# A change to a kernel

A Trainium2 kernel in Tile for eight cores. Each change is traced through the code before it is run; then its result is given, and at the end why.

## The inputs

From the reference program:

~~~python
kernel_name = 'mk_vit_tower_cls_d1_tok_img256_r4_f965d7'
~~~

The reference program's inputs, by name, type and shape, before any split over the cores:

~~~text
x: bfloat16 [32, 64, 64, 3]
cls_tok: bfloat16 [1, 1, 64]
L0_tok_fc0_w: bfloat16 [3, 32]
L0_tok_fc0_b: bfloat16 [32]
L0_tok_sw0: bfloat16 [32, 32, 20, 20]
L0_tok_cw0: bfloat16 [32, 32]
L0_tok_cb0: bfloat16 [32]
L0_tok_sw1: bfloat16 [32, 32, 20, 20]
L0_tok_cw1: bfloat16 [32, 32]
L0_tok_cb1: bfloat16 [32]
L0_tok_sw2: bfloat16 [32, 32, 20, 20]
L0_tok_cw2: bfloat16 [32, 32]
L0_tok_cb2: bfloat16 [32]
L0_tok_sw3: bfloat16 [32, 32, 20, 20]
L0_tok_cw3: bfloat16 [32, 32]
L0_tok_cb3: bfloat16 [32]
L0_tok_fc1_w: bfloat16 [32, 64]
L0_tok_fc1_b: bfloat16 [64]
L0_tok_fc2_w: bfloat16 [64, 1]
L0_tok_fc2_b: bfloat16 [1]
L0_attn_w_qkv: bfloat16 [64, 192]
L0_attn_b_qkv: bfloat16 [192]
L0_attn_w_proj: bfloat16 [64, 64]
L0_attn_b_proj: bfloat16 [64]
L0_ffn_gate_w: bfloat16 [64, 64]
L0_ffn_lattice_weights: bfloat16 [64, 64, 64]
L0_ffn_out_w: bfloat16 [64, 64]
L0_ffn_out_b: bfloat16 [64]
L0_ffn_ln_g: bfloat16 [64]
L0_ffn_ln_b: bfloat16 [64]
~~~

## The kernel

This version passes the check below.

~~~python
import numpy as np
from concourse import mybir
AF = mybir.ActivationFunctionType
ALU = mybir.AluOpType
AX = mybir.AxisListType
BF = mybir.dt.bfloat16
F16 = mybir.dt.float16
F32 = mybir.dt.float32
DBG = None
def input_shard_spec():
    return {"x": (("core_a", "core_b", "hbm"), None, None, None)}
def _tower_consts():
    k = np.arange(20)
    n = np.arange(64)
    C = np.cos(2 * np.pi * np.outer(k, n) / 64)
    S = np.sin(2 * np.pi * np.outer(k, n) / 64)
    kx = 5 * np.arange(4)[None, :] + np.arange(5)[:, None]
    D1 = np.zeros((2, 64, 2, 2, 5, 4))
    E2 = np.zeros((2, 64, 2, 2, 64))
    for e in range(2):
        for s in range(5):
            for q in range(4):
                D1[e, :, e, 0, s, q] = C[kx[s, q]] / 8
                D1[e, :, e, 1, s, q] = -S[kx[s, q]] / 8
                j = e * 32 + s * 4 + q
                for p in range(2):
                    E2[p, j, 0, e, :] = C[kx[s, q]] / 8
                    E2[p, j, 1, e, :] = -S[kx[s, q]] / 8
    D2 = np.zeros((2, 64, 2, 20, 2, 2))
    for p in range(2):
        D2[p, :, 0, :, p, 0] = C.T / 8
        D2[p, :, 0, :, p, 1] = -S.T / 8
        D2[p, :, 1, :, p, 0] = S.T / 8
        D2[p, :, 1, :, p, 1] = C.T / 8
    al = np.full((20, 1), 2.0)
    al[0] = 1.0
    E1 = np.zeros((2, 64, 2, 64))
    for o in range(2):
        v = E1[o, :40].reshape(20, 2, 2, 64)
        v[:, 0, 0] = al * C / 8
        v[:, 0, 1] = al * S / 8
        v[:, 1, 0] = -al * S / 8
        v[:, 1, 1] = al * C / 8
    E1 = E1.reshape(2, 64, 2, 2, 32).transpose(0, 1, 3, 2, 4)
    I = np.eye(128)
    wm = np.zeros((4, 32, 4))
    for g in range(4):
        wm[g, :, g] = 1
    rep = np.zeros((128, 128))
    rep[:32] = np.tile(np.eye(32), (1, 4))
    s12 = np.zeros((128, 16))
    for q in range(4):
        for ch in range(3):
            s12[ch, q * 3 + ch] = 1
            s12[q * 3 + ch, 12 + q] = 1
    parts = [I, D1.reshape(128, 80), D2.reshape(128, 160), wm.reshape(128, 4), s12,
             E1.reshape(128, 128), E2.reshape(128, 256), rep]
    return np.concatenate(parts, 1).astype(np.float16)
def _attn_consts():
    l = np.arange(65)
    band = (np.abs(l[:, None] - l[None, :]) <= 32).astype(np.float32)
    am = np.ones((2, 64, 2, 66))
    am[:, :, 0, :65] = band[1:][None]
    am[:, :, 1, :65] = band[0]
    am[:, 31, 0, 65] = 0
    npad = np.zeros((2, 64, 2))
    npad[:, :, 0] = np.abs(l[1:] - 32)[None]
    npad[:, :, 1] = 32
    qb = np.zeros((4, 32, 2, 32))
    for hh in range(4):
        for hg in range(2):
            qb[hh, :8, hg, hg * 4 + hh] = 1
    sel = np.zeros((4, 32, 128))
    dg = np.zeros((4, 32, 8, 8))
    for b in range(4):
        sel[b, :8, b] = 1
        for h in range(8):
            dg[b, h, h, :] = 1
    parts = [am.reshape(128, 132), npad.reshape(128, 2), qb.reshape(128, 64),
             sel.reshape(128, 128), dg.reshape(128, 64)]
    return np.concatenate(parts, 1).astype(np.float16)
def kernel(tc, ins, outs):
    nc = tc.nc
    PE, DVE, ACT, POOL, SP = nc.tensor, nc.vector, nc.scalar, nc.gpsimd, nc.sync
    def dump(name, ap):
        if DBG is None:
            return
        DBG(nc, name, ap)
    with (
        tc.sbuf_pool(name="cst", bufs=1) as cst,
        tc.sbuf_pool(name="act", bufs=1) as act,
        tc.sbuf_pool(name="wk", bufs=2) as wk,
        tc.psum_pool(name="ps", bufs=4) as psp,
        tc.psum_pool(name="pd", bufs=2) as pdp,
    ):
        rr = [0]
        def single():
            return psp.tile([128, 512], F32, name="one", tag="ps")
        def single16(dt=F16):
            return psp.tile([128, 1024], dt, name="one16", tag="ps")
        def double():
            return pdp.tile([128, 2, 512], F32, name="two", tag="pd")
        def bank():
            rr[0] += 1
            if rr[0] % 3 < 2:
                return single()
            return double()[:, 0]
        def bank16(dt=F16):
            rr[0] += 1
            if rr[0] % 3 < 2:
                return single16(dt)
            return pdp.tile([128, 2048], dt, name="two16", tag="pd")[:, 0:1024]
        evs = [0]
        def warm(n):
            t = single()
            for _ in range(n):
                PE.matmul(t[:], lhsT=wt[:, 0:128], rhs=wt[:], start=True, stop=True)
        def evict(out, in_, eng=None):
            if eng is None:
                evs[0] += 1
                eng = DVE if evs[0] % 2 else ACT
            if eng is ACT:
                ACT.copy(out, in_)
            else:
                eng.tensor_copy(out, in_)
        XW = 2 * 192 + 32
        xraw = cst.tile([128, XW], BF, name="xraw")
        DVE.memset(xraw[:, 384:XW], 0.0)
        tcn = _tower_consts()
        acn = _attn_consts()
        c1d = nc.inline_tensor(tcn, "tower_consts")
        c2d = nc.inline_tensor(acn, "attn_consts")
        c1 = cst.tile([128, tcn.shape[1]], F16, name="c1")
        Wd = [cst.tile([128, 32, 100], BF, name=f"Wd{i}") for i in range(4)]
        def load_w(l, engs):
            for q in range(4):
                engs[q % len(engs)].dma_start(
                    out=Wd[l][32 * q:32 * q + 32],
                    in_=ins[f"L0_tok_sw{l}"][:, :, 5 * q:5 * q + 5, :].rearrange("i o x y -> i o (x y)"))
        RA = cst.tile([3, 32], BF, name="RA")
        RD = cst.tile([2, 32], BF, name="RD")
        RB = cst.tile([3, 32], BF, name="RB")
        RC = cst.tile([2, 64], BF, name="RC")
        b2 = cst.tile([128, 1], BF, name="b2")
        cwn = cst.tile([128, 32], BF, name="cwn")
        fc1n = cst.tile([32, 64], BF, name="fc1n")
        def load_x(e, eng):
            eng.dma_start(out=xraw[64 * e:64 * e + 64, 0:384].rearrange("h (p f) -> h p f", p=2),
                          in_=ins["x"].rearrange("(p e) h w c -> e h p (w c)", e=2)[e])
        msched = tc.manual_schedule()
        msched.__enter__()
        zt = cst.tile([128, 1], F32, name="zt")
        DVE.memset(zt[:], 0.0)
        DVE.memset(xraw[:, 384:XW], 0.0)
        load_x(0, SP)
        ACT.dma_start(out=c1[:, 0:388], in_=c1d[:, 0:388])
        load_x(1, SP)
        load_w(0, [SP])
        wt = cst.tile([128, 512], BF, name="wt")
        DVE.memset(wt[:], 0.0)
        Wr = [cst.tile([128, 5, 5, 4, 32, 4], BF, name=f"Wr{i}") for i in range(2)]
        wz = [t[:].rearrange("p s a b c d -> p s (a b c d)").bitcast(F32) for t in Wr]
        wzh = [t[:].rearrange("p s a b c d -> p s (a b c d)").rearrange("p s (x y) -> p s x y", y=512) for t in Wr]
        def zero(i, s0, s1):
            DVE.tensor_copy(wzh[i][:, s0:s1], wt[:].unsqueeze(1).unsqueeze(1).to_broadcast([128, s1 - s0, 5, 512]))
        zero(0, 0, 2)
        gd = cst.tile([128, 1], F32, name="gd")
        ACT.activation(gd[:], zt[:], AF.Gelu)
        ACT.copy(wz[1][:, 0:2], zt[:].unsqueeze(2).to_broadcast([128, 2, 1280]))
        zero(0, 2, 4)
        POOL.memset(wz[0][:, 4:5], 0.0)
        POOL.dma_start(out=RA[0:3, :], in_=ins["L0_tok_fc0_w"][:, :])
        POOL.dma_start(out=cwn[0:32, :], in_=ins["L0_tok_cw0"][:, :])
        POOL.dma_start(out=RD[0:1, :], in_=ins["L0_tok_fc0_b"][:].unsqueeze(0))
        POOL.dma_start(out=RD[1:2, :], in_=ins["L0_tok_cb0"][:].unsqueeze(0))
        for l in range(1, 4):
            SP.dma_start(out=cwn[32 * l:32 * l + 32, :], in_=ins[f"L0_tok_cw{l}"][:, :])
            SP.dma_start(out=RB[l - 1:l, :], in_=ins[f"L0_tok_cb{l}"][:].unsqueeze(0))
        SP.dma_start(out=c1[:, 388:900], in_=c1d[:, 388:900])
        load_w(1, [SP])
        SP.dma_start(out=fc1n[:], in_=ins["L0_tok_fc1_w"][:, :])
        SP.dma_start(out=RC[0:1, :], in_=ins["L0_tok_fc1_b"][:].unsqueeze(0))
        SP.dma_start(out=RC[1:2, :], in_=ins["L0_tok_fc2_w"].rearrange("a b -> b a"))
        SP.dma_start(out=b2[:], in_=ins["L0_tok_fc2_b"][:].unsqueeze(0).to_broadcast([128, 1]))
        ident = c1[:, 0:128]
        D1 = c1[:, 128:208]
        D2 = c1[:, 208:368].rearrange("p (r n) -> p r n", r=2)
        wm4 = c1[:, 368:372]
        s12 = c1[0:3, 372:384]
        m12 = c1[0:12, 384:388]
        E1 = c1[:, 388:516].rearrange("p (a n) -> p a n", a=2)
        E2 = c1[:, 516:772].rearrange("p (r n) -> p r n", r=2)
        rep = c1[0:32, 772:900]
        idq = ident.rearrange("p (q a o) -> p q a o", q=4, a=2)
        c2 = cst.tile([128, acn.shape[1]], F16, name="c2")
        wqkv = cst.tile([65, 192], BF, name="wqkv")
        wproj = cst.tile([65, 64], BF, name="wproj")
        gwn = cst.tile([64, 64], BF, name="gwn")
        own = cst.tile([64, 64], BF, name="own")
        oww = cst.tile([128, 64], BF, name="oww")
        obb = cst.tile([128, 64], BF, name="obb")
        Wl = cst.tile([128, 32, 64], BF, name="Wl")
        lng = cst.tile([128, 64], BF, name="lng")
        lnb = cst.tile([128, 64], BF, name="lnb")
        clsb = cst.tile([128, 64], BF, name="clsb")
        load_w(2, [SP])
        SP.dma_start(out=c2[:], in_=c2d[:, :])
        SP.dma_start(out=wqkv[0:64, :], in_=ins["L0_attn_w_qkv"][:, :])
        SP.dma_start(out=wqkv[64:65, :], in_=ins["L0_attn_b_qkv"][:].unsqueeze(0))
        SP.dma_start(out=wproj[0:64, :], in_=ins["L0_attn_w_proj"][:, :])
        SP.dma_start(out=wproj[64:65, :], in_=ins["L0_attn_b_proj"][:].unsqueeze(0))
        SP.dma_start(out=gwn[:], in_=ins["L0_ffn_gate_w"][:, :])
        SP.dma_start(out=own[:], in_=ins["L0_ffn_out_w"][:, :])
        SP.dma_start(out=obb[:], in_=ins["L0_ffn_out_b"][:].unsqueeze(0).to_broadcast([128, 64]))
        SP.dma_start(out=lng[:], in_=ins["L0_ffn_ln_g"][:].unsqueeze(0).to_broadcast([128, 64]))
        SP.dma_start(out=lnb[:], in_=ins["L0_ffn_ln_b"][:].unsqueeze(0).to_broadcast([128, 64]))
        DVE.memset(clsb[:], 0.0)
        SP.dma_start(out=clsb[0:4, :], in_=ins["cls_tok"][0].to_broadcast([4, 64]))
        load_w(3, [SP])
        SP.dma_start(out=Wl[:], in_=ins["L0_ffn_lattice_weights"][:].rearrange("(c e) d o -> (e d) c o", e=2))
        xD = [act.tile([128, 2, 16, 128], F16, name=f"xD{i}") for i in range(2)]
        xB = act.tile([128, 16, 2, 64, 2], F16, name="xB")
        Ysb = act.tile([128, 80, 32], F16, name="Ysb")
        xf = act.tile([128, 5, 28, 8], F16, name="xf")
        Gsb = act.tile([128, 5, 4, 64], F16, name="Gsb")
        Gt = act.tile([128, 32, 128], F16, name="Gt")
        X2 = act.tile([128, 2, 64, 32], F16, name="X2")
        xc = act.tile([128, 8, 128], BF, name="xc")
        F0T = cst.tile([128, 4, 4, 32], F16, name="F0T")
        POOL.memset(F0T[:].rearrange("p a b c -> p (a b c)").bitcast(F32), 0.0)
        POOL.memset(xf[:, :, 20:28], 0.0)
        POOL.memset(Gsb[:].rearrange("p a b c -> p (a b c)").bitcast(F32), 0.0)
        POOL.memset(Gt[:].rearrange("p a b -> p (a b)").bitcast(F32), 0.0)
        def fwd2(lhs, rows, dst):
            for s in range(5):
                fs = single()[0:rows, 0:160]
                for e in range(2):
                    for ri in range(2):
                        PE.matmul(fs[:, 80 * e:80 * e + 80], lhsT=lhs(e * 40 + ri * 20 + s * 4), rhs=D2[:, ri, :], start=ri == 0, stop=ri == 1)
                evict(dst[:, s, 0:20].rearrange("p k (e z) -> p k e z", e=2), fs.rearrange("p (e k z) -> p k e z", e=2, k=20))
        def reorder(l, q0, q1, s=None, eng=None):
            sl = slice(0, 5) if s is None else slice(s, s + 1)
            n = 5 if s is None else 1
            for q in range(q0, q1):
                evict(
                    Wr[l % 2][32 * q:32 * q + 32, sl, :, q].rearrange("p s g o j -> p (s g) o j"),
                    Wd[l][32 * q:32 * q + 32, :, 20 * sl.start:20 * sl.start + 20 * n].rearrange("p o (g j) -> p g o j", j=4), eng or DVE)
        idb = cst.tile([128, 128], BF, name="idb")
        DVE.tensor_copy(idb[:], ident)
        warm(6)
        y0 = single()
        for ch in range(3):
            PE.matmul(y0[:, 80 * ch:80 * ch + 80], lhsT=xraw[:, 0:384].rearrange("p (w c) -> p w c", c=3)[:, :, ch], rhs=D1, start=True, stop=True)
        Y0 = act.tile([128, 80, 3], F16, name="Y0")
        DVE.tensor_copy(Y0[:], y0[:, 0:240].rearrange("p (c j) -> p j c", c=3))
        xfc = act.tile([12, 5, 20, 8], F16, name="xfc16")
        fwd2(lambda j: Y0[:, j:j + 4, :], 12, xfc)
        bk = single16(BF)
        for u in range(4):
            for p in range(2):
                for v in range(4):
                    w = 16 * u + 4 * v
                    c0 = p * 192 + w * 3
                    PE.transpose(bk[32 * u:32 * u + 32, (p * 4 + v) * 128:(p * 4 + v + 1) * 128], xraw[:, c0:c0 + 32], idb[:])
        ACT.copy(xc[:].rearrange("p a b -> p (a b)"), bk[:])
        sm = single()
        PE.matmul(sm[0:12, 0:32], lhsT=s12, rhs=RA[0:3, :], start=True, stop=True)
        F0 = cst.tile([12, 4, 32], BF, name="F0")
        DVE.tensor_tensor(out=F0[:], in0=sm[0:12, 0:32].unsqueeze(1).to_broadcast([12, 4, 32]), in1=m12.unsqueeze(2).to_broadcast([12, 4, 32]), op=ALU.mult)
        for s in range(5):
            xs = single()[:, 0:160]
            PE.matmul(xs, lhsT=F0[:].rearrange("p q c -> p (q c)"), rhs=xfc[:, s].rearrange("p a b -> p (a b)"), start=True, stop=True)
            evict(xf[:, s, 0:20].rearrange("p a b -> p (a b)"), xs, ACT)
        cwT = cst.tile([128, 4, 32], F32, name="cwT")
        BD = cst.tile([128, 4, 4, 32], F16, name="BD")
        A = cst.tile([32, 4, 4, 32], F32, name="A")
        bv = cst.tile([128, 12], F32, name="bv")
        r = cst.tile([128, 8], F32, name="r")
        negr = cst.tile([128, 8], F32, name="negr")
        bias = cst.tile([128, 8], F32, name="bias")
        def repl(rows, eng):
            k, n = rows.shape
            rp = cst.tile([k, 128 // n, n], BF, name=f"rp{rows.name}")
            eng.tensor_copy(rp[:], rows[:].unsqueeze(1).to_broadcast([k, 128 // n, n]))
            return rp
        def columns(rp, dst, eng=DVE):
            k = rp.shape[0]
            cb = single()
            PE.matmul(cb[:, 0:k], lhsT=rp[:].rearrange("p a b -> p (a b)"), rhs=idb[0:k, 0:k], start=True, stop=True)
            evict(bv[:, dst:dst + k], cb[:, 0:k], eng)
        def conv_prep(l0, l1, e1=DVE, e2=DVE):
            lo, hi = 32 * l0, 32 * l1
            tcw = single16(BF)
            for g in range(4):
                if l0 == 0:
                    PE.transpose(tcw[32 * g:32 * g + 32, 0:32], cwn[0:32, :], idb[0:32, 0:32])
                else:
                    PE.transpose(tcw[32 * g:32 * g + 32, 0:128], cwn[:], idb[:])
            evict(cwT[:, l0:l1].rearrange("p a b -> p (a b)"), tcw[:, lo:hi], e1)
            for l in range(l0, l1):
                e2.tensor_tensor(out=BD[:, l], in0=cwT[:, l, :].unsqueeze(1).to_broadcast([128, 4, 32]),
                                  in1=wm4.unsqueeze(2).to_broadcast([128, 4, 32]), op=ALU.mult)
        def chain_a(l, eng=DVE):
            eng.tensor_tensor(out=A[:, l], in0=cwT[0:32, l, :].unsqueeze(1).to_broadcast([32, 4, 32]),
                              in1=Wd[l][0:32, :, 0].unsqueeze(1).to_broadcast([32, 4, 32]), op=ALU.add)
        pcs = {}
        def chain_b1(l):
            pcs[l] = pc = single()
            PE.matmul(pc[:, 0:1], lhsT=A[:, l].rearrange("p a b -> p (a b)"), rhs=r[0:32, l:l + 1], start=True, stop=True)
        def chain_b2(l, eng=ACT):
            if eng is DVE:
                DVE.tensor_tensor(out=bias[:, l:l + 1], in0=pcs[l][:, 0:1], in1=bv[:, 4 + l:5 + l], op=ALU.add)
                return
            ACT.activation(bias[:, l:l + 1], pcs[l][:, 0:1], AF.Identity, bias=bv[:, 4 + l:5 + l])
        def chain_b3(l):
            ACT.activation(r[:, l + 1:l + 2], bias[:, l:l + 1], AF.Gelu)
            POOL.tensor_scalar(out=negr[:, l + 1:l + 2], in0=r[:, l + 1:l + 2], scalar1=-1.0, scalar2=0.0, op0=ALU.mult, op1=ALU.add)
        def chain_b(l):
            chain_b1(l)
            chain_b2(l)
            chain_b3(l)
        FC1 = cst.tile([128, 2, 2, 64], BF, name="FC1")
        fc2 = cst.tile([128, 2], F16, name="fc2")
        hc = cst.tile([128, 1], F32, name="hc")
        fc1f = cst.tile([32, 2, 64], F32, name="fc1f")
        r1b = cst.tile([64, 128], F32, name="r1b")
        t_ = cst.tile([128, 2], F32, name="t_")
        def fc_prep_a():
            rp = cst.tile([2, 2, 64], BF, name="rp8")
            DVE.tensor_copy(rp[:], RC[:].unsqueeze(1).to_broadcast([2, 2, 64]))
            for a in range(2):
                DVE.tensor_copy(fc1f[:, a], fc1n[:])
            wv = wm4.rearrange("p (a b) -> p a b", b=2)
            DVE.tensor_tensor(out=t_[:], in0=wv[:, :, 0], in1=wv[:, :, 1], op=ALU.add)
            return rp
        def fc_prep_b0(rp):
            fr = single()
            PE.matmul(fr[:, 0:64], lhsT=rep, rhs=fc1n[:], start=True, stop=True)
            PE.matmul(fr[:, 64:66], lhsT=rp[:].rearrange("p a b -> p (a b)"), rhs=idb[0:2, 0:2], start=True, stop=True)
            for a in range(2):
                DVE.tensor_tensor(out=FC1[:, a], in0=fr[:, 0:64].unsqueeze(1).to_broadcast([128, 2, 64]),
                                  in1=wm4[:, 2 * a:2 * a + 2].unsqueeze(2).to_broadcast([128, 2, 64]), op=ALU.mult)
            DVE.tensor_copy(bv[:, 8:10], fr[:, 64:66])
        def fc_prep_b1():
            fr = single()
            PE.matmul(fr[:, 0:1], lhsT=fc1f[:].rearrange("p a b -> p (a b)"), rhs=r[0:32, 4:5], start=True, stop=True)
            ACT.activation(bias[:, 4:5], fr[:, 0:1], AF.Identity, bias=bv[:, 8:9])
            ACT.activation(r[:, 5:6], bias[:, 4:5], AF.Gelu)
        def fc_prep_b2():
            DVE.tensor_scalar(out=fc2[:], in0=t_[:], scalar1=bv[:, 9:10], scalar2=None, op0=ALU.mult)
            DVE.tensor_scalar(out=negr[:, 5:6], in0=r[:, 5:6], scalar1=-1.0, scalar2=None, op0=ALU.mult)
            DVE.tensor_copy(r1b[:], r[0:64, 5:6].to_broadcast([64, 128]))
        def fc_prep_c():
            pc = single()
            PE.matmul(pc[:, 0:1], lhsT=r1b[:], rhs=bv[0:64, 9:10], start=True, stop=True)
            DVE.tensor_tensor(out=hc[:], in0=pc[:, 0:1], in1=b2[:], op=ALU.add)
        conv0 = cst.tile([128, 4, 128], F16, name="conv0")
        reorder(0, 0, 3)
        for s in range(5):
            reorder(0, 3, 4, s)
        rpA = repl(RA, POOL)
        POOL.memset(wz[1][:, 2:3], 0.0)
        columns(rpA, 0, ACT)
        conv_prep(0, 1, ACT, POOL)
        warm(7)
        F0d = F0T[:].rearrange("p a b c -> p (a b c)")
        for u in range(4):
            POOL.tensor_tensor(out=F0d[:, 160 * u:160 * u + 12].rearrange("p (a b) -> p a b", b=3), in0=bv[:, 0:3].unsqueeze(1).to_broadcast([128, 4, 3]),
                               in1=wm4.unsqueeze(2).to_broadcast([128, 4, 3]), op=ALU.mult)
        rpD = repl(RD, POOL)
        chain_a(0, POOL)
        POOL.memset(wz[1][:, 3:5], 0.0)
        rpB = repl(RB, DVE)
        def prep0a():
            cv0p = single()
            for u in range(4):
                PE.matmul(cv0p[:, 128 * u:128 * u + 128], lhsT=F0T[:, u].rearrange("p a b -> p (a b)"), rhs=BD[:, 0].rearrange("p a b -> p (a b)"), start=True, stop=True)
            ACT.copy(conv0[:].rearrange("p a b -> p (a b)"), cv0p[:])
            columns(rpD, 3, ACT)
            ACT.copy(r[:, 0:1], bv[:, 3:4])
        selE = cst.tile([128, 64, 64], F16, name="selE")
        amask = c2[:, 0:132].rearrange("p (a j) -> p a j", a=2)
        npad = c2[:, 132:134]
        qbm = c2[:, 134:198].rearrange("p (a j) -> p a j", a=2)
        selc = c2[:, 198:326]
        dgm = c2[:, 326:390].rearrange("p (a j) -> p a j", a=8)
        wpad = cst.tile([65, 2, 2, 4, 32], BF, name="wpad")
        negm = cst.tile([128, 2, 66], BF, name="negm")
        npow = cst.tile([128, 3], F32, name="npow")
        xT = cst.tile([65, 4, 65], F16, name="xT")
        va = cst.tile([65, 4, 8, 9], F16, name="va")
        oT = cst.tile([65, 3, 128], F16, name="oT")
        xT2 = cst.tile([128, 384], F16, name="xT2")
        lat = cst.tile([128, 384], F16, name="lat")
        gwT = cst.tile([64, 64], BF, name="gwT")
        h1 = cst.tile([128, 3, 64], F32, name="h1")
        xl = cst.tile([128, 3, 64], F16, name="xl")
        def attn_prep_pool():
            POOL.memset(npow[:], -0.5)
            POOL.memset(wpad[:], 0.0)
            for i in range(2):
                POOL.tensor_copy(wpad[:, i, :, :, 0:8], wqkv[:, 64 * i:64 * i + 64].rearrange("p (a b c) -> p a b c", a=2, b=4))
            POOL.tensor_scalar(out=negm[:], in0=amask, scalar1=-1.0, scalar2=1.0e30, op0=ALU.add, op1=ALU.mult)
            POOL.memset(xT[64:65], 1.0)
            POOL.memset(va[:], 1.0)
            POOL.memset(oT[64:65], 1.0)
            POOL.memset(xT2[:, 260:384], 0.0)
            POOL.memset(lat[:], 0.0)
            POOL.tensor_copy(h1[:, 2], clsb[:])
        def stats(srcs, n0, n1, mv, rs, eps_extra=None):
            st = wk.tile([128, 3, 6], F32, name="st")
            for i in range(n0, n1):
                DVE.bn_stats(st[:, i], srcs[i])
            for i in range(n0, n1):
                DVE.bn_aggr(mv[:, i], st[:, i])
            DVE.tensor_scalar(out=rs[:, n0:n1], in0=mv[:, n0:n1, 1], scalar1=1e-5, scalar2=None, op0=ALU.add)
            POOL.tensor_tensor(out=rs[:, n0:n1], in0=rs[:, n0:n1], in1=npow[:, n0:n1], op=ALU.pow)
        def norm(eng, out, src, i, mv, rs):
            eng.tensor_scalar(out=out, in0=src, scalar1=mv[:, i, 0:1], scalar2=rs[:, i:i + 1], op0=ALU.subtract, op1=ALU.mult)
        mv1 = cst.tile([128, 3, 2], F32, name="mv1")
        rs1 = cst.tile([128, 3], F32, name="rs1")
        def attn_prep_a():
            stats([None, None, h1[:, 2]], 2, 3, mv1, rs1)
        def attn_prep_b():
            tw = single16(BF)
            PE.transpose(tw[0:64, 0:64], gwn[:], idb[0:64, 0:64])
            for g in range(2):
                PE.transpose(tw[64 * g:64 * g + 64, 64:128], own[:], idb[0:64, 0:64])
            DVE.tensor_copy(gwT[:], tw[0:64, 0:64])
            DVE.tensor_copy(oww[:], tw[:, 64:128])
        def attn_prep_b1():
            norm(DVE, xl[:, 2], h1[:, 2], 2, mv1, rs1)
        def attn_prep_c():
            tc_ = single16()
            PE.transpose(tc_[0:64, 0:4], xl[0:4, 2, :], ident[0:4, 0:4])
            DVE.tensor_copy(xT[0:64, :, 0], tc_[0:64, 0:4])
        obs = {}
        def conv(l, u, p):
            if (l, u) not in obs:
                if u == 2:
                    obs[l, u] = [single(), single()]
                else:
                    t = double()
                    obs[l, u] = [t[:, 0], t[:, 1], t]
            ob = obs[l, u][p]
            if l == 0:
                PE.matmul(ob[:], lhsT=conv0[:, u], rhs=xc[:, 4 * p:4 * p + 4, :].rearrange("p a b -> p (a b)"), start=True, stop=False, skip_group_check=True)
            else:
                PE.matmul(ob[:], lhsT=BD[:, l].rearrange("p a b -> p (a b)"), rhs=xD[l % 2][:, p, 4 * u:4 * u + 4, :].rearrange("p a b -> p (a b)"), start=True, stop=False, skip_group_check=True)
        def gtrans(s, engs):
            tb = single16()
            for e in range(2):
                PE.transpose(tb[:, 128 * e:128 * e + 128], Gsb[:, s, 2 * e:2 * e + 2, :].rearrange("p z k -> p (z k)"), ident)
            for p in range(2):
                evict(Gt[64 * p:64 * p + 64].rearrange("k o (z e j) -> k z e j o", z=2, e=2)[:, p, :, 4 * s:4 * s + 4],
                      tb[64 * p:64 * p + 64, 0:256].rearrange("k (e q o) -> k e q o", e=2, q=4), engs[p])
        def gtrans_e(s):
            for e in range(2):
                tb = single16()
                PE.transpose(tb[:, 0:128], Gsb[:, s, 2 * e:2 * e + 2, :].rearrange("p z k -> p (z k)"), ident)
                for p in range(2):
                    evict(Gt[64 * p:64 * p + 64].rearrange("k o (z e j) -> k z e j o", z=2, e=2)[:, p, e, 4 * s:4 * s + 4],
                          tb[64 * p:64 * p + 64, 0:128].rearrange("k (q o) -> k q o", q=4), [DVE, ACT][e])
        def inv_y(hw, oh, h8, eng):
            xb = single()
            for o in range(8):
                PE.matmul(xb[:, o * 64:o * 64 + 64],
                          lhsT=Gt[:, 16 * oh + 8 * h8 + o, :], rhs=E1[:, hw], start=True, stop=True)
            o0 = oh * 16 + h8 * 8
            evict(X2[:, hw, :, o0:o0 + 8], xb[:].rearrange("p (o n) -> p n o", o=8), eng)
        for l in range(4):
            dst = xD[(l + 1) % 2]
            W = Wr[l % 2]
            nr = negr[:, l + 1:l + 2]
            for s in range(5):
                gb = single()
                for g in range(5):
                    for j in range(4):
                        ky = 4 * g + j
                        PE.matmul(gb[:, ky * 8:ky * 8 + 48], lhsT=W[:, s, g, :, :, j].rearrange("p q o -> p (q o)"),
                                  rhs=xf[:, s, ky:ky + 6, :].rearrange("p a b -> p (a b)"), start=True, stop=True)
                evict(Gsb[:, s, :, 0:40].rearrange("p z (k r) -> p z k r", r=2), gb[:, 0:160].rearrange("p (k z r) -> p z k r", z=4, r=2), ACT)
                if s > 0:
                    if s == 4 and l > 0:
                        gtrans_e(3)
                    else:
                        gtrans(s - 1, [DVE, ACT] if l == 3 else [ACT, ACT])
                if l == 1 and s == 3:
                    rp8 = fc_prep_a()
                    attn_prep_b()
                if l in (1, 2) and s == 0:
                    chain_a(l + 1)
                    reorder(l + 1, 0, 3)
                if l > 0 and s == 0:
                    chain_b3(l)
                if l == 3 and s == 0:
                    attn_prep_a()
                if l == 3 and s == 2:
                    fc_prep_b1()
                if l == 3 and s == 3:
                    fc_prep_b2()
                    attn_prep_b1()
                if s == 2 and l in (1, 2):
                    g0 = 64 * (l - 1)
                    POOL.tensor_copy(selE[g0:g0 + 64], ident[g0:g0 + 64, g0:g0 + 64].unsqueeze(2).to_broadcast([64, 64, 64]))
                    if l == 2:
                        attn_prep_pool()
                if l == 0 and s == 0:
                    prep0a()
                if l == 0 and s == 1:
                    chain_b(0)
                    reorder(1, 2, 3, eng=POOL)
                    columns(rpB, 5)
                    conv_prep(1, 4)
                    chain_a(1)
                    reorder(1, 0, 2)
                if l == 0 and s in (1, 2):
                    conv(0, s - 1, 0)
                    conv(0, s - 1, 1)
            gtrans_e(4)
            if l < 3:
                chain_b1(l + 1)
                chain_b2(l + 1, DVE)
            if l == 2:
                fc_prep_b0(rp8)
            inv_y(0, 0, 0, DVE)
            inv_y(0, 0, 1, ACT)
            inv_y(0, 1, 0, DVE)
            inv_y(0, 1, 1, ACT)
            inv_y(1, 0, 0, ACT)
            inv_y(1, 0, 1, DVE)
            def out(u, parts=((0, 1),)):
                for ps in parts:
                    for v in range(4):
                        w0 = (u % 2) * 16 + 4 * v
                        for ri in range(2):
                            for p in ps:
                                PE.matmul(obs[l, u][p][:, 128 * v:128 * v + 128],
                                          lhsT=X2[64 * p:64 * p + 64, u // 2, ri * 32 + w0:ri * 32 + w0 + 4, :].rearrange("p a b -> p (a b)"),
                                          rhs=E2[64 * p:64 * p + 64, ri, :], start=False, stop=ri == 1, skip_group_check=True)
            tmps = {}
            def gelu(u):
                tmps[u] = tmp = wk.tile([128, 2, 512], F32, name="gtmp", bufs=3)
                if u < 2:
                    ACT.activation(tmp[:], obs[l, u][2][:], AF.Gelu, bias=bias[:, l:l + 1])
                else:
                    for p in range(2):
                        ACT.activation(tmp[:, p], obs[l, u][p][:], AF.Gelu, bias=bias[:, l:l + 1])
            def centre(u, p):
                dv = dst[:, p, 4 * u:4 * u + 4, :].rearrange("p b c -> p (b c)")
                if p == 0:
                    POOL.tensor_scalar(out=dv, in0=tmps[u][:, p], scalar1=nr, scalar2=1.0, op0=ALU.add, op1=ALU.mult)
                else:
                    DVE.tensor_scalar(out=dv, in0=tmps[u][:, p], scalar1=nr, scalar2=None, op0=ALU.add)
            def trans(u, ps, eng):
                tb = single16()
                n = len(ps)
                for i, p in enumerate(ps):
                    tv = tb[:, 512 * i:512 * i + 512].rearrange("p (c x k) -> p x c k", c=16, k=2)
                    for v in range(4):
                        PE.transpose(tv[:, 4 * v:4 * v + 4], dst[:, p, u * 4 + v, :], ident)
                evict(xB[:, :, ps[0]:ps[0] + n, 16 * u:16 * u + 16, :].rearrange("p c z x k -> p z c (x k)"),
                      tb[:, 0:512 * n].rearrange("p (z c x) -> p z c x", z=n, c=16), eng)
            out(0)
            gelu(0)
            inv_y(1, 1, 0, DVE)
            inv_y(1, 1, 1, DVE)
            for p in range(2):
                centre(0, p)
            out(1)
            gelu(1)
            centre(1, 0)
            centre(1, 1)
            if l < 3:
                reorder(l + 1, 3, 4)
            for p in range(2):
                conv(l, 2, p)
            out(2)
            gelu(2)
            if l == 3:
                for p in range(2):
                    conv(l, 3, p)
                out(3)
                gelu(3)
                for u in (2, 3):
                    for p in range(2):
                        centre(u, p)
                break
            for p in range(2):
                conv(l, 3, p)
            out(3)
            gelu(3)
            centre(2, 0)
            centre(2, 1)
            trans(0, (0, 1), DVE)
            trans(1, (0, 1), ACT)
            centre(3, 0)
            centre(3, 1)
            trans(2, (0, 1), DVE)
            trans(3, (0,), DVE)
            trans(3, (1,), ACT)
            conv(l + 1, 0, 0)
            conv(l + 1, 0, 1)
            c0 = 0
            for k, n in enumerate((4, 4, 6, 6, 4, 4, 4)):
                yb = single()
                for c in range(n):
                    PE.matmul(yb[:, 80 * c:80 * c + 80], lhsT=xB[:, (c0 + c) // 2, :, :, c % 2].rearrange("p z w -> p (z w)"), rhs=D1, start=True, stop=True)
                evict(Ysb[:, :, c0:c0 + n], yb[:, 0:80 * n].rearrange("p (c j) -> p j c", c=n), [ACT, DVE][k % 2])
                c0 += n
            conv(l + 1, 1, 0)
            conv(l + 1, 1, 1)
            fwd2(lambda j: Ysb[:, j:j + 4, :].rearrange("p a b -> p (a b)"), 128, xf)
        x4 = xD[0]
        ht = single()
        htv = ht[:, 0:128].rearrange("p (z w) -> p z w", z=2)
        g1s = {}
        def fc1(k):
            u, a = k // 2, k % 2
            fb = double()
            for p in range(2):
                PE.matmul(fb[:, p], lhsT=FC1[:, a].rearrange("p a b -> p (a b)"), rhs=x4[:, p, 4 * u:4 * u + 4, :].rearrange("p a b -> p (a b)"), start=True, stop=True)
            tmp = wk.tile([128, 2, 512], F32, name="gtmp", bufs=3)
            g1 = wk.tile([128, 2, 512], F16, name="g1", bufs=3)
            for sl in ([slice(0, 2)] if k < 7 else [slice(0, 1), slice(1, 2)]):
                ACT.activation(tmp[:, sl], fb[:, sl], AF.Gelu, bias=bias[:, 4:5])
                DVE.tensor_scalar(out=g1[:, sl], in0=tmp[:, sl], scalar1=negr[:, 5:6], scalar2=None, op0=ALU.add)
            g1s[k] = g1
        def fc2m(k):
            u, a = k // 2, k % 2
            for p in range(2):
                for v in range(4):
                    w = 16 * u + 4 * v + 2 * a
                    PE.matmul(htv[:, p, w:w + 2], lhsT=g1s[k][:, p, 128 * v:128 * v + 128], rhs=fc2[:], start=True, stop=True, skip_group_check=True)
        fc1(0)
        warm(3)
        fc1(1)
        warm(1)
        fc_prep_c()
        attn_prep_c()
        for k in range(2, 8):
            fc1(k)
            if k > 2:
                fc2m(k - 3)
            warm(1)
        fc2m(5)
        fc2m(6)
        warm(2)
        fc2m(7)
        ACT.activation(gd[:], zt[:], AF.Exp)
        warm(7)
        stats([htv[:, 0], htv[:, 1]], 0, 2, mv1, rs1)
        DVE.tensor_scalar(out=h1[:, 0:2], in0=htv, scalar1=hc[:], scalar2=None, op0=ALU.add)
        tx = single16()
        for p in range(2):
            norm(DVE, xl[:, p], htv[:, p], p, mv1, rs1)
            PE.transpose(tx[0:64, 128 * p:128 * p + 128], xl[:, p, :], ident)
        DVE.tensor_copy(xT[0:64, :, 1:65], tx[0:64, 0:256].rearrange("p (b t) -> p b t", b=4))
        xTf = xT[:].rearrange("p b t -> p (b t)")
        qT = cst.tile([128, 2, 4, 65], F16, name="qT")
        kT = cst.tile([128, 2, 4, 65], F16, name="kT")
        for hg in range(2):
            for i, t in enumerate((qT, kT)):
                pb = double()[:, 0] if i else single()
                PE.matmul(pb[:, 0:260], lhsT=wpad[:, i, hg].rearrange("p a b -> p (a b)"), rhs=xTf, start=True, stop=True)
                evict(t[:, hg].rearrange("p a b -> p (a b)"), pb[:, 0:260], [DVE, ACT][i])
        vb = single()
        for b in range(4):
            PE.matmul(vb[0:65, 64 * b:64 * b + 64], lhsT=xT[:, b, :], rhs=wqkv[:, 128:192], start=True, stop=True)
        ACT.copy(va[:, :, :, 0:8], vb[0:65, 0:256].rearrange("p (b a d) -> p b a d", b=4, a=8))
        QB = cst.tile([128, 2, 4, 32], F16, name="QB")
        for hg in range(2):
            POOL.tensor_tensor(out=QB[:, hg], in0=qT[:, hg, :, 0:1].to_broadcast([128, 4, 32]), in1=qbm[:, hg].unsqueeze(1).to_broadcast([128, 4, 32]), op=ALU.mult)
        sc = float(1.0 / np.sqrt(8.0))
        mx = cst.tile([128, 17], F32, name="mx")
        nb = cst.tile([128, 1], F32, name="nb")
        Pm = Ysb[:].rearrange("p a b -> p (a b)")[:, 0:1122].rearrange("p (a b) -> p a b", b=66)
        PT = cst.tile([65, 17, 128], F16, name="PT")
        Sm = X2[:].rearrange("p a b c -> p (a b c)").bitcast(F32)[:, 0:1056].rearrange("p (a b) -> p a b", b=66)
        sbs = {}
        def scores(hh):
            n = 4 if hh < 4 else 1
            sbs[hh] = sb = single() if hh % 2 == 0 else double()[:, 0]
            PE.matmul(sb[:, 0:66 * n], lhsT=idb[:], rhs=negm[:, hh // 4:hh // 4 + 1, :].to_broadcast([128, n, 66]), start=True, stop=False, skip_group_check=True)
            if hh < 4:
                for p in range(2):
                    for hg in range(2):
                        for e in range(2):
                            PE.matmul(sb[64 * e:64 * e + 64, (p * 2 + hg) * 66:(p * 2 + hg) * 66 + 65],
                                      lhsT=qT[32 * hh:32 * hh + 8, hg, p * 2 + e, 1:65], rhs=kT[32 * hh:32 * hh + 8, hg, p * 2 + e, :],
                                      start=False, stop=True, tile_position=(32 * hh, 64 * e), skip_group_check=True)
            else:
                for b in range(4):
                    for hg in range(2):
                        PE.matmul(sb[32 * b:32 * b + 32, 0:65], lhsT=QB[:, hg, b, :], rhs=kT[:, hg, b, :], start=False, stop=hg == 1, skip_group_check=True)
        def soft(hh):
            n = 4 if hh < 4 else 1
            sl = slice(4 * hh, 4 * hh + n)
            sv = sbs[hh][:, 0:66 * n].rearrange("p (a j) -> p a j", a=n)
            DVE.tensor_reduce(out=mx[:, sl], in_=sv, axis=AX.X, op=ALU.max)
            if hh < 4:
                z = Sm[:, 4 * hh:4 * hh + 4]
                DVE.tensor_tensor(out=z, in0=sv, in1=mx[:, sl].unsqueeze(2).to_broadcast([128, n, 66]), op=ALU.subtract)
                ACT.activation(Pm[:, sl], z, AF.Exp, scale=sc)
            else:
                DVE.tensor_scalar(out=nb[:], in0=mx[:, sl], scalar1=-sc, scalar2=None, op0=ALU.mult)
                ACT.activation(Pm[:, 16], sv[:, 0], AF.Exp, scale=sc, bias=nb[:])
        def ptrans(hh, eng):
            n = 4 if hh < 4 else 1
            tb = single16()
            for i in range(n):
                PE.transpose(tb[0:65, 128 * i:128 * i + 128], Pm[:, 4 * hh + i, 0:65], ident)
            evict(PT[:, 4 * hh:4 * hh + n].rearrange("p a b -> p (a b)"), tb[0:65, 0:128 * n], eng)
        ob = double()[:, 0]
        oc = double()[:, 0]
        obv = ob[:, 0:144].rearrange("p (z g k d) -> p z g k d", z=2, g=2, k=4)
        def av(hh):
            for p in range(2):
                for hg in range(2):
                    for e in range(2):
                        PE.matmul(obv[64 * e:64 * e + 64, p, hg, hh, :], lhsT=PT[:, hh * 4 + p * 2 + hg, 64 * e:64 * e + 64],
                                  rhs=va[:, p * 2 + e, hg * 4 + hh, :], start=True, stop=True, skip_group_check=True)
        for hh in range(5):
            scores(hh)
        for hh in range(3):
            soft(hh)
        ptrans(0, ACT)
        soft(3)
        soft(4)
        ptrans(1, DVE)
        ptrans(2, ACT)
        ptrans(3, DVE)
        av(0)
        av(1)
        ptrans(4, ACT)
        av(2)
        av(3)
        for b in range(4):
            PE.matmul(oc[32 * b:32 * b + 32, 0:72], lhsT=PT[:, 16, 32 * b:32 * b + 32], rhs=va[:, b].rearrange("p a d -> p (a d)"), start=True, stop=True, skip_group_check=True)
        den = cst.tile([128, 17], F32, name="den")
        DVE.scalar_tensor_tensor(out=den[:, 0:16].rearrange("p (z g k) -> p z g k", z=2, g=2), in0=Pm[:, 0:16, 65].rearrange("p (k z g) -> p z g k", k=4, z=2),
                                 scalar=npad[:, 0:1], in1=obv[:, :, :, :, 8], op0=ALU.mult, op1=ALU.add)
        DVE.scalar_tensor_tensor(out=den[:, 16:17], in0=Pm[:, 16, 65:66], scalar=npad[:, 1:2], in1=oc[:, 8:9], op0=ALU.mult, op1=ALU.add)
        DVE.reciprocal(den[:], den[:])
        oM = cst.tile([128, 2, 64], F16, name="oM")
        DVE.tensor_tensor(out=oM[:].rearrange("p z (g d) -> p (z g) d", d=8), in0=ob[:, 0:144].rearrange("p (g d) -> p g d", d=9)[:, :, 0:8],
                          in1=den[:, 0:16].unsqueeze(2).to_broadcast([128, 16, 8]), op=ALU.mult)
        oC = cst.tile([128, 8, 8], F16, name="oC")
        DVE.scalar_tensor_tensor(out=oC[:], in0=oc[:, 0:72].rearrange("p (a d) -> p a d", d=9)[:, :, 0:8], scalar=den[:, 16:17], in1=dgm, op0=ALU.mult, op1=ALU.mult)
        tb = single16()
        for p in range(2):
            PE.transpose(tb[0:64, 128 * p:128 * p + 128], oM[:, p, :], ident)
        DVE.tensor_copy(oT[0:64, 0:2].rearrange("p a b -> p (a b)"), tb[0:64, 0:256])
        tb = single()
        PE.matmul(tb[0:64, 0:128], lhsT=oC[:].rearrange("p a d -> p (a d)"), rhs=selc, start=True, stop=True)
        ACT.copy(oT[0:64, 2, :], tb[0:64, 0:128])
        pr = single()
        for i in range(3):
            PE.matmul(pr[:, 64 * i:64 * i + 64], lhsT=oT[:, i, :], rhs=wproj[:], start=True, stop=True)
        warm(7)
        h2 = cst.tile([128, 3, 64], F32, name="h2")
        DVE.tensor_tensor(out=h2[:], in0=pr[:, 0:192].rearrange("p (a b) -> p a b", a=3), in1=h1[:], op=ALU.add)
        mv2 = cst.tile([128, 3, 2], F32, name="mv2")
        rs2 = cst.tile([128, 3], F32, name="rs2")
        stats([h2[:, 0], h2[:, 1], h2[:, 2]], 0, 3, mv2, rs2)
        x2h = cst.tile([128, 3, 64], F16, name="x2h")
        x2b = cst.tile([128, 3, 64], F32, name="x2b")
        hb = cst.tile([128, 3, 64], F32, name="hb")
        for i in range(3):
            norm([DVE, DVE, POOL][i], x2h[:, i], h2[:, i], i, mv2, rs2)
        tb = single16()
        for i in range(3):
            n = 128 if i < 2 else 4
            for rep in range(2):
                PE.transpose(tb[64 * rep:64 * rep + 64, 128 * i:128 * i + n], x2h[0:n, i, :], ident[0:n, 0:n])
        DVE.tensor_copy(xT2[:, 0:260], tb[:, 0:260])
        for i in range(3):
            norm(POOL, x2b[:, i], h2[:, i], i, mv2, rs2)
        POOL.tensor_tensor(out=x2b[:], in0=x2b[:], in1=obb[:].unsqueeze(1).to_broadcast([128, 3, 64]), op=ALU.add)
        POOL.tensor_tensor(out=hb[:], in0=h2[:], in1=lnb[:].unsqueeze(1).to_broadcast([128, 3, 64]), op=ALU.add)
        warm(1)
        lg = single()
        for i in range(3):
            PE.matmul(lg[:, 64 * i:64 * i + 64], lhsT=xT2[0:64, 128 * i:128 * i + 128], rhs=gwT[:], start=True, stop=True)
        warm(5)
        lgs = cst.tile([128, 3, 64], F32, name="lgs")
        m8 = cst.tile([128, 3, 8], F32, name="m8")
        nm = cst.tile([128, 3], F32, name="nm")
        mr = cst.tile([128, 3, 64], F32, name="mr")
        ex = cst.tile([128, 3, 64], F32, name="ex")
        sS = cst.tile([128, 3, 64], F16, name="sS")
        ssum = cst.tile([128, 3], F32, name="ssum")
        for i in range(3):
            DVE.max(m8[:, i], lg[:, 64 * i:64 * i + 64])
        ACT.copy(lgs[:].rearrange("p a b -> p (a b)"), lg[:, 0:192])
        DVE.tensor_scalar(out=nm[:], in0=m8[:, :, 0], scalar1=-1.0, scalar2=None, op0=ALU.mult)
        for i in range(3):
            ACT.activation(ex[:, i], lgs[:, i], AF.Exp, bias=nm[:, i:i + 1])
        DVE.tensor_copy(m8[:, :, 6:8], m8[:, :, 0:2])
        for i in range(3):
            DVE.match_replace(out=mr[:, i], in_to_replace=m8[:, i], in_values=lgs[:, i], imm_value=-3.0e38)
        for i in range(3):
            DVE.scalar_tensor_tensor(out=sS[:, i], in0=mr[:, i], scalar=-1.0e38, in1=ex[:, i], op0=ALU.is_lt, op1=ALU.mult, accum_out=ssum[:, i:i + 1])
        tb = single16()
        for i in range(3):
            n = 128 if i < 2 else 4
            for rep in range(2):
                PE.transpose(tb[64 * rep:64 * rep + 64, 128 * i:128 * i + n], sS[0:n, i, :], ident[0:n, 0:n])
        warm(1)
        sT = cst.tile([128, 260], F16, name="sT")
        DVE.tensor_copy(sT[:], tb[:, 0:260])
        DVE.reciprocal(ssum[:], ssum[:])
        la = single()
        kinds = "DBDPBDPBDPBDPAEA"
        lag = {"D": 6, "A": 4, "P": 6, "E": 2, "B": 5}
        zt_ = {}
        zs_ = {}
        todo = {}
        for j, k in enumerate(kinds):
            todo.setdefault(j + lag[k], []).append(j)
        nacc = [0]
        xb2 = xT2[:, 0:260].unsqueeze(1).to_broadcast([128, 2, 260])
        zfl = [t[:].rearrange("p s a b c d -> p (s a b c d)").bitcast(F16) for t in Wr]
        def zbuf(i, j):
            return zfl[i][:, 520 * j:520 * j + 520].rearrange("p (h t) -> p h t", h=2)
        def zsel(j):
            k = kinds[j]
            if k in "DA":
                t = double()
                zb = [t[:, 0], t[:, 1]]
            else:
                zb = [single(), single()]
            for h in range(2):
                c = 2 * j + h
                PE.matmul(zb[h][:, 0:260], lhsT=selE[64 * h:64 * h + 64, 2 * c:2 * c + 2, :].rearrange("p a b -> p (a b)"), rhs=sT[64 * h:64 * h + 64, :], start=True, stop=True)
            z = zbuf(0, j)
            if k == "D":
                DVE.tensor_tensor(out=z, in0=t[:, :, 0:260], in1=xb2, op=ALU.mult)
            elif k == "E":
                for h in range(2):
                    DVE.tensor_tensor(out=z[:, h], in0=zb[h][:, 0:260], in1=xb2[:, h], op=ALU.mult)
            else:
                zs_[j] = zs = zbuf(1, j)
                if k == "A":
                    ACT.copy(zs, t[:, :, 0:260])
                else:
                    for h in range(2):
                        ACT.copy(zs[:, h], zb[h][:, 0:260])
            zt_[j] = z
        def zmul(j):
            if kinds[j] in "AB":
                DVE.tensor_tensor(out=zt_[j], in0=zs_[j], in1=xb2, op=ALU.mult)
        def zacc(j):
            for h in range(2):
                PE.matmul(la[64 * h:64 * h + 64, 0:260], lhsT=Wl[:, 2 * j + h, :], rhs=zt_[j][:, h], start=nacc[0] == 0, stop=nacc[0] == 15, skip_group_check=True)
            nacc[0] += 1
        for t_i in range(max(todo) + 1):
            if t_i < 16:
                zsel(t_i)
                if kinds[t_i] == "P":
                    POOL.tensor_tensor(out=zt_[t_i], in0=zs_[t_i], in1=xb2, op=ALU.mult)
            if 1 <= t_i < 17:
                zmul(t_i - 1)
            for j in todo.get(t_i, []):
                zacc(j)
        DVE.tensor_copy(lat[:, 0:128], la[:, 0:128])
        ACT.copy(lat[:, 128:260], la[:, 128:260])
        pr = single()
        for i in range(3):
            PE.matmul(pr[:, 64 * i:64 * i + 64], lhsT=lat[:, 128 * i:128 * i + 128], rhs=oww[:], start=True, stop=True)
        hh_ = cst.tile([128, 3, 64], F32, name="hh_")
        for i in range(3):
            DVE.scalar_tensor_tensor(out=hh_[:, i], in0=pr[:, 64 * i:64 * i + 64], scalar=ssum[:, i:i + 1], in1=x2b[:, i], op0=ALU.mult, op1=ALU.add)
        mv3 = cst.tile([128, 3, 2], F32, name="mv3")
        rs3 = cst.tile([128, 3], F32, name="rs3")
        stats([hh_[:, 0], hh_[:, 1], hh_[:, 2]], 0, 3, mv3, rs3)
        yn = cst.tile([128, 3, 64], F32, name="yn")
        finm = cst.tile([128, 128], BF, name="finm")
        finc = cst.tile([4, 64], BF, name="finc")
        for i in range(3):
            DVE.scalar_tensor_tensor(out=yn[:, i], in0=hh_[:, i], scalar=mv3[:, i, 0:1], in1=lng[:], op0=ALU.subtract, op1=ALU.mult)
        for i in range(3):
            n = 128 if i < 2 else 4
            DVE.scalar_tensor_tensor(out=finm[:, 64 * i:64 * i + 64] if i < 2 else finc[:], in0=yn[0:n, i], scalar=rs3[0:n, i:i + 1], in1=hb[0:n, i], op0=ALU.mult, op1=ALU.add)
        msched.__exit__(None, None, None)
        evm = cst.tile([128, 8, 128], BF, name="evm")
        evc = cst.tile([4, 8, 64], BF, name="evc")
        with tc.collective(replica_groups=[list(range(8))], shared_outs=[evm[:], evc[:]], sems=1) as cc:
            (recv,) = cc.sems
            cc.remote_dma_broadcast_einops(evm[:], finm[:], remote_sem=recv, repeat="R p f -> S p R f")
            cc.remote_dma_broadcast_einops(evc[:], finc[:], remote_sem=recv, repeat="R p f -> S p R f")
            cc.wait_inc(recv, 32, acquire=[evm[:], evc[:]])
        o = outs[0]
        og = o.rearrange("(g e) t d -> e t g d", e=2)
        for e in range(2):
            [SP, ACT][e].dma_start(out=og[e, 1:65], in_=evm[64 * e:64 * e + 64].rearrange("p r (z d) -> p (r z) d", z=2))
        SP.dma_start(out=o.rearrange("(r b) t d -> b t r d", r=8)[:, 0], in_=evc[:])
~~~

## The check

Each version is built for the chip and then run in the instruction-level simulator with its race detector on. The run must end, and the outputs must be finite and agree with the reference within bounds. A version can fail by a data race, a semaphore race, a deadlock, NaN or inf, wrong values, a read of memory that it has not written, or a refusal by the build. The simulator fills memory that was never written with NaN and refuses most reads of bytes that still belong to an earlier tile. Tile gives a tile its slot at its first write; tiles of one tag take their slots in the order in which the code first writes them, while other ready work may be reordered; a deadlock over slots is found when the kernel is built. The race detector takes semaphore waits and drains, with what follows from them, as order. Queue order serves between TensorE's matmuls and transposes, except in the row-tile case below; on another engine it does not order a compute instruction's write after an earlier compute instruction's read, whatever the distance. It also counts as data races, when nothing orders them, two engines on one PSUM bank and 32-partition quadrant, reads included; two matmuls from different row tiles of one tiling mode into one bank and quadrant; and two Pool instructions in which different Q7 cores both read or both write the same 16 partitions, the cores being counted from each operand's start partition. A wait on an engine's compute instruction covers its earlier compute instructions. Most reads of SBUF or PSUM bytes last written under another tensor's name are refused, padding included.

## Change 1, to the kernel above

~~~diff
--- before.py
+++ after.py
@@ -443,7 +443,14 @@
                     t = double()
                     obs[l, u] = [t[:, 0], t[:, 1], t]
             ob = obs[l, u][p]
-            if l == 0:
+            if l == 0 and u >= 2:
+                PE.matmul(ob[:], lhsT=conv0[64:128, u], rhs=xc[64:128, 4 * p:4 * p + 4, :].rearrange("p a b -> p (a b)"), start=True, stop=False, skip_group_check=True)
+            elif l > 0 and u >= 2:
+                for h in range(2):
+                    hs = slice(64 * h, 64 * h + 64)
+                    PE.matmul(ob[hs], lhsT=BD[hs, l, 2 * h:2 * h + 2, :].rearrange("p a b -> p (a b)"),
+                              rhs=xD[l % 2][hs, p, 4 * u:4 * u + 4, :].rearrange("p a b -> p (a b)"), start=True, stop=False, skip_group_check=True)
+            elif l == 0:
                 PE.matmul(ob[:], lhsT=conv0[:, u], rhs=xc[:, 4 * p:4 * p + 4, :].rearrange("p a b -> p (a b)"), start=True, stop=False, skip_group_check=True)
             else:
                 PE.matmul(ob[:], lhsT=BD[:, l].rearrange("p a b -> p (a b)"), rhs=xD[l % 2][:, p, 4 * u:4 * u + 4, :].rearrange("p a b -> p (a b)"), start=True, stop=False, skip_group_check=True)
@@ -481,7 +488,7 @@
                                   rhs=xf[:, s, ky:ky + 6, :].rearrange("p a b -> p (a b)"), start=True, stop=True)
                 evict(Gsb[:, s, :, 0:40].rearrange("p z (k r) -> p z k r", r=2), gb[:, 0:160].rearrange("p (k z r) -> p z k r", z=4, r=2), ACT)
                 if s > 0:
-                    if s == 4 and l > 0:
+                    if s == 4:
                         gtrans_e(3)
                     else:
                         gtrans(s - 1, [DVE, ACT] if l == 3 else [ACT, ACT])
~~~

### Trace

1. Hunks.
 - Hunk 1, first branch: `conv` at `l == 0 and u >= 2` contracts rows 64–127 of `conv0` and `xc` only, writing all 128 partitions of `ob`. Second branch, `l > 0 and u >= 2`: two 64×64 matmuls per `ob`, rows and output partitions 64h..64h+63. These `ob` come from `[single(), single()]` for u=2 (tag `ps`) and `double()` for u=3 (tag `pd`).
 - Hunk 2: at l=0, s=4, `gtrans_e(3)` replaces `gtrans(3, [ACT, ACT])`: two `ps` tiles instead of one, and one evict engine per e.

2. Are the dropped rows at l=0 zero? `F0d[:, 160 * u:160 * u + 12]` fills columns 160u..160u+11. With 128 columns per u, that is local column 32u. `conv0[:, u]` therefore has nonzero rows 32u..32u+11: 64–75 for u=2 and 96–107 for u=3. Both lie inside 64:128, and the rest of `F0T` is zeroed by `POOL.memset(F0T...)`. `xc` is written whole from `bk`. The value is unchanged.

3. Is the l>0 split correct? `BD` is masked by `wm4`, so column group g is nonzero only on rows 32g..32g+31. Groups 2h and 2h+1 need only rows 64h..64h+63. Slice `BD[hs, l, 2*h:2*h+2, :]` gives M=64, and `ob[hs]` has 64 partitions by 512 columns, one full bank. Both operands start at 0 or 64, matching legal tile positions. By the Trainium skill's PSUM page, a starting matmul clears bits over only the quadrants it writes, so h=1 clears quadrants 2–3 and leaves h=0's bits alone. Values and accumulation bits hold.

4. Do the two l>0 halves collide with each other? They are on row tiles 0 and 64, in one bank, but the outputs occupy quadrants 0–1 and 2–3. They share no bank and quadrant, so this pair closes.

5. Who writes the same bank next? `out(u)` issues `lhsT=X2[64 * p:64 * p + 64, ...]` with `rhs=E2[64 * p:64 * p + 64, ri, :]` into `obs[l, u][p]`. K=64, M=4·32=128, so row tile 64p, 64 rows by 128 columns, all four quadrants. Before the change the conv ahead of it was K=128, occupying the full array rather than a row tile of the same mode.

6. First trip, l=0, u=2. The PE order is:
 - `conv(0,2,0)`: rows 64–127, M=128, bank of `obs[0,2][0]`, quadrants 0–3;
 - `conv(0,2,1)`: rows 64–127, bank of `obs[0,2][1]`;
 - `out(2)`, v=0, ri=0, p=0: rows 0–63, M=128, bank of `obs[0,2][0]`, quadrants 0–3.

 The first and third share one tiling mode (64×128), sit on row tiles 64 and 0, and write one bank in all quadrants; the third overlaps the first's columns 0–127. For p=1 both are on row tile 64, which queue order covers.

7. Does any wait separate them? `out(2)` reads `X2[:, 1]`, whose last evicts are `inv_y(1, 1, 0, DVE)` and `inv_y(1, 1, 1, DVE)`. They were issued before `conv(0,2,0)` and depend on earlier PE work, so a wait on them does not cover the conv. The slot wait of `conv(0,2,1)` is on release of an earlier tile, also older. `gelu(2)` reads the bank only after `out(2)`. Nothing from another engine follows the conv and precedes `out(2)`. `reorder(l + 1, 3, 4)` is DVE work with no such edge.

8. Would the scheduler insert a wait? The bank dependency between two TensorE writes gives queue order only; the check does not accept that across row tiles of one tiling mode in one bank and quadrant. The Trainium skill's PSUM page says two TensorE writes from different row tiles of one mode into one bank and quadrant raise the collision error. The suspicion stands.

9. u=3 at l=0 repeats it: `conv(0,3,0)` and `conv(0,3,1)` on row tile 64, then `out(3)` p=0 on row tile 0 in the same bank. For l>0, conv h=1 (row tile 64, quadrants 2–3) precedes `out` p=0 on row tile 0, and h=0 precedes p=1 on row tile 64. Those are 64×64 against 64×128 modes, so the stated collision clause does not plainly reach them, though queue order across row tiles is also doubtful there.

10. Hunk 2. At l=0, s=4, `obs[0,0]` and `obs[0,1]` hold the two `pd` slots; `ps` has four slots, and the u=2 tiles are not yet written. Each `gtrans_e` tile is freed by its own evict. Its DVE evict waits on PE transposes of `Gsb[:, 3]`, already evicted by ACT. The earlier DVE work (`conv_prep`, `chain_a`, `reorder`) waits on nothing later. The slices `[:, p, e, 12:16]` for p and e cover the same `Gt` elements as before. No cycle and no gap.

11. Values, slots and bits survive. The certain fault is step 6: at l=0 the half-row conv and `out(2)` with p=0 write one bank and quadrant from row tiles 64 and 0 with nothing ordering them. The forecast is a data race on PSUM.

Verdict before the run: it fails with a data race (chance of passing: 6 in 100).

### Result

The version failed with a data race.

~~~text
concourse.bass_interp.WorkerRaceCondition: Worker process crashed during simulation: 1 (exit code 1), 2 (exit code 1), 3 (exit code 1), 4 (exit code 1), 5 (exit code 1), 6 (exit code 1), 7 (exit code 1), 8 (exit code 1)
Worker 1 raised bass_rust.PsumBankConflict: PSUM bank conflict (core 0): PE WRITE(one_678) and the earlier PE WRITE(one_678) both use PSUM bank 0, partitions 0-31, and nothing orders them: the earlier instruction is PE instruction #602 and engine PE is only synchronized with PE instructions through #568. PSUM collision: two Tensor Engine matmuls from different row tiles (stationary operands at SBUF partitions 64 and 0, tiling mode 64x128) write the same PSUM bank quadrant (partitions 0-127 and 0-127) without ordering. The PE array runs different row tiles of one tiling mode concurrently; on tr [cut]
Prior Instruction I-680 :  PE Matmult wait:S[Activation_88]>=35 out=[dt.float32@one_678_set:[[512, 128], [1, 512]]] in=[dt.bfloat16@xc_204_set+65536:[[1024, 64], [1, 512]], dt.float16@conv0_322_set+33024:[[512, 64], [1, 128]]] start_tensor_calc=True stop_tensor_calc=False tile_size=(64, 128) tile_position=(64, 0) ldweights=False  layer=timed_kernel
Current Instruction I-682 :  PE Matmult out=[dt.float32@one_678_set:[[512, 128], [1, 128]]] in=[dt.float16@c1_111_set+516:[[900, 64], [1, 128]], dt.float16@X2_203_set+2048:[[4096, 64], [1, 128]]] start_tensor_calc=False stop_tensor_calc=False tile_size=(64, 128) tile_position=(0, 0) ldweights=False  layer=timed_kernel
Prior Instruction Traceback:
File "kernel.py", line 584, in kernel
conv(l, 2, p)
File "kernel.py", line 447, in conv
PE.matmul(ob[:], lhsT=conv0[64:128, u], rhs=xc[64:128, 4 * p:4 * p + 4, :].rearrange("p a b -> p (a b)"), start=True, stop=False, skip_group_check=True)
~~~

## Trying a fix

Step 6 found it: PE #602 is conv(0,2,0), row tile 64; I-682 is out(2), p=0, row tile 0. Likely #568 is the last inv_y matmul, reached through X2's evict. Issuing both late convs before inv_y(1, 1, ...) makes that wait cover them, layers above 0 included.

~~~diff
--- before.py
+++ after.py
@@ -571,4 +571,7 @@
             out(0)
             gelu(0)
+            for u in (2, 3):
+                for p in range(2):
+                    conv(l, u, p)
             inv_y(1, 1, 0, DVE)
             inv_y(1, 1, 1, DVE)
@@ -581,11 +584,7 @@
             if l < 3:
                 reorder(l + 1, 3, 4)
-            for p in range(2):
-                conv(l, 2, p)
             out(2)
             gelu(2)
             if l == 3:
-                for p in range(2):
-                    conv(l, 3, p)
                 out(3)
                 gelu(3)
@@ -594,6 +593,4 @@
                         centre(u, p)
                 break
-            for p in range(2):
-                conv(l, 3, p)
             out(3)
             gelu(3)
~~~

out(2) waits for the DVE evict of inv_y(1, 1, 1), which waits for PE matmuls now issued after all late convs, so both u=2 and u=3 are ordered. The new risk is slots: u=2 holds two of four ps slots, leaving two for inv_y; u=3 takes the pd slot that gelu(0), issued earlier, frees. No cycle appears. All half-row convs stay. An unseen fault in the 64x64 halves remains possible. Chance of passing: 88 in 100.

The patched version passed the check.

The run confirms that the new order closes the reported race at u=2, and it reports none at u=3; the patched version was not run on a chip. The patch cures the fault and keeps both hunks. It gives up an overlap: the u=3 conv needs the slot that `gelu(0)` frees, so the `inv_y(1, 1, ...)` matmuls now queue behind that `gelu`. Whether layers above 0 needed the order is not proven. The reading of #568 stays a likely one.

## Why change 1 failed

The deciding rule is in the message and on the Trainium skill's PSUM page: different row tiles of one tiling mode may not write one bank and quadrant at once, and queue order does not separate them. Before the change the 128-row conv used the whole array, so it was no row tile of `out`'s mode.

A chip would be at risk too: the PSUM page reports measured error 1004, or silently wrong sums at 1-2 columns, when such writes overlap.

The trace in hindsight. Steps 5 to 8 decided it: step 6 named the pair and step 7 found no wait between its two writes.

The result bears out step 8's answer that the pair gets queue order only, which does not serve across row tiles of one tiling mode in one bank and quadrant. The first run stopped before step 9's cases. The patched version keeps both splits and passes, but with u=3 and the layers above 0 ordered as well, so it does not tell whether the 64×64 halves against the 64×128 mode would have been reported. Step 10's hunk 2 is kept in the patched version, so its closing is borne out.

To carry over. When a matmul is trimmed so that it no longer uses all 128 rows, compare its row tile and mode with every earlier and later matmul into the same bank and quadrant, and look for a real wait between different row tiles of one mode.
